# A change to a kernel

A Trainium2 kernel in raw Bass. Each change is traced through the code before it is run; then its result is given, and at the end why.

## The inputs

The reference program's inputs, by name, type and shape:

~~~text
L0_attn_x: float32 [8, 512, 256]
L0_attn_ln_w: float32 [256]
L0_attn_ln_b: float32 [256]
L0_attn_Wq: float32 [256, 256]
L0_attn_Wk: float32 [256, 256]
L0_attn_Wv: float32 [256, 512]
L0_attn_Wg: float32 [256, 512]
L0_attn_g_norm_w: float32 [128]
L0_attn_Wo: float32 [512, 256]
L0_ffn_wqkv: float32 [2, 256, 1536]
L0_ffn_q_scale: float32 [2, 64]
L0_ffn_k_scale: float32 [2, 64]
L0_ffn_wo: float32 [2, 512, 256]
L0_ffn_ln_g: float32 [2, 256]
L0_ffn_ln_b: float32 [2, 256]
L0_ffn_w1: float32 [2, 256, 1364]
L0_ffn_b1: float32 [2, 1364]
L0_ffn_w2: float32 [2, 682, 256]
L0_ffn_b2: float32 [2, 256]
L1_attn_W_DQ: float32 [256, 64]
L1_attn_W_UQ: float32 [64, 256]
L1_attn_W_QR: float32 [64, 128]
L1_attn_W_DKV: float32 [256, 64]
L1_attn_W_UK: float32 [64, 256]
L1_attn_W_UV: float32 [64, 256]
L1_attn_W_KR: float32 [256, 8]
L1_attn_W_O: float32 [256, 256]
L1_ffn_gate_w: float32 [256, 8]
L1_ffn_w1: float32 [8, 256, 1024]
L1_ffn_w2: float32 [8, 1024, 256]
~~~

## The kernel

This version passes the check below. Parts that the changes do not touch are left out, as marked.

~~~python
import concourse.bass as bass
from concourse import mybir
from contextlib import ExitStack
# ... lines 4 to 9 stand in the diff
P = 128
B, T, D = 8, 512, 256
NT = T // P
DC = D // P
# ... lines 14 to 16 left out
DEPTH, HEADS, DH, WINDOW = 2, 8, 64, 128
INNER = HEADS * DH
HID = 682
HCH = 120
NHC = 6
HSZ = [min(HCH, HID - HCH * c) for c in range(NHC)]
LH, LDH, LDR, LAT = 16, 16, 8, 64
LG = 4
# ... lines 25 to 30 stand in the diff
    else:
        j = [("curT", t) for t in range(NT)]
    j += [("v", t) for t in range(NT)]
    for t in range(NT):
# ... lines 35 to 38 left out
    j += [("S", u) for u in range(2 * NT)]
# ... lines 40 to 50 left out
def dve_jobs(l):
# ... lines 52 to 59 left out
    if l == 0:
        for t in range(NT):
            j += [("AT", t)] + ([("st", t)] if t < NT - 1 else []) + [("ro", t)]
    j += [("wo", t) for t in range(NT)]
    j += [("a", c) for c in range(NHC)]
    j += [("w2", t) for t in range(NT)]
    if l == 0:
        j += [("rout", t) for t in range(NT)]
    else:
        j += [("lat",), ("kr",)] + [("kc", g) for g in range(LG)] + [("lq", g) for g in range(LG)]
        for h in range(LH):
# ... lines 71 to 96 stand in the diff
    with ctx:
        def sb(name, shape, dt=F32):
            return ctx.enter_context(nc.sbuf_tensor(f"L{l}_{name}", shape, dt))
        def sem(name):
            return ctx.enter_context(nc.semaphore(f"L{l}_{name}"))
        W = {}
        first = (("rWqk", [P, DC, 512]), ("rWv", [P, DC, RV]), ("rWg", [P, DC, RV]), ("rWo", [P, RH, D]),
                 ("rln", [P, 2, DC]), ("rgn", [P, 1]), ("rC", [P, NT, 8, 32]), ("rS", [P, NT, 8, 2, 32]))
# ... lines 105 to 111 left out
        for n, shape in (second if l else first) + both + layer:
# ... lines 113 to 116 left out
        ident = sb("ident", [P, P])
# ... lines 118 to 121 left out
        x_tm = sb("x_tm", [P, NT, D])
        xn = sb("xn", [P, NT, D])
        cur = sb("cur", [P, NT, D])
        curT = sb("curT", [P, DC, T + 1])
# ... lines 126 to 132 left out
        s_tm = sb("s_tm", [P, NT, D])
# ... lines 134 to 159 left out
        hT = qkT.rearrange("p c n -> p (c n)")[:, 0:NHC * T].rearrange("p (c n) -> p c n", c=NHC)
# ... lines 161 to 166 left out
        rm1 = view(2 * T).rearrange("p (b n) -> p b n", b=2)
        rm2 = view(2 * T).rearrange("p (b n) -> p b n", b=2)
        latT = view(2 * T).rearrange("p (b n) -> p b n", b=2)
        aT = view(LG * T).rearrange("p (g n) -> p g n", g=LG)
# ... lines 171 to 176 stand in the diff
        ssq = sb("ssq", [P, NT, 16])
        rinv = sb("rinv", [P, NT, 16])
        mx = sb("mx", [P, 2 * NT, 4])
        rsum = sb("rsum", [P, 2 * NT, 4])
# ... lines 181 to 183 left out
        rd = sb("rd", [P, NT, LH])
        rt = sb("rt", [P, 8, NT, E])
        rt1 = sb("rt1", [P, 8, NT])
        pA = [ctx.enter_context(nc.psum_tensor(f"L{l}_pA{i}", [P, 1024], F32)) for i in range(2)]
        pD = [ctx.enter_context(nc.psum_tensor(f"L{l}_pD{i}", [P, 1024], F32)) for i in range(2)]
        loaded = sem("loaded")
        const_p = sem("const_p")
        const_v = sem("const_v")
        per_batch = []
        def bsem(name):
            s = sem(name)
            per_batch.append(s)
            return s
        x_in = bsem("x_in")
        mmA = bsem("mmA")
        outA = bsem("outA")
        mmD = bsem("mmD")
        outD = bsem("outD")
        v_step = bsem("v_step")
# ... lines 203 to 205 left out
        rstd = bsem("rstd")
# ... lines 207 to 218 left out
        shifted = [bsem(f"shifted{t}") for t in range(NT)]
        fin_silu = bsem("fin_silu")
        x1_rdy = bsem("x1_rdy")
        stores = bsem("stores")
# ... lines 223 to 229 stand in the diff
        block = ctx.enter_context(nc.Block())
        names = list(W)
        @block.sync
        def _(sp):
# ... lines 234 to 244 stand in the diff
                    if t == 0:
                        sp.dma_start(hB[0:1, 0, :], I["zrow"]).then_inc(shifted[t], 16)
                    else:
# ... lines 248 to 273 stand in the diff
            def slotA(name):
                k = AJ[name]
                assert k == na[0], (name, k, na[0])
                na[0] += 1
                if k >= 2:
                    pe.wait_ge(outA, k - 1)
                return pA[k % 2]
            def slotD(name):
                k = DJ[name]
                assert k == nd[0], (name, k, nd[0])
                nd[0] += 1
                if k >= 2:
                    pe.wait_ge(outD, k - 1)
                return pD[k % 2]
# ... lines 288 to 300 left out
            def latent_attention():
# ... lines 302 to 304 left out
                xT = lambda c: curT[:, c, 1:T + 1]
# ... lines 306 to 326 left out
                def values(g):
                    pe.wait_ge(masked, 4 * g + 4)
                    pe.wait_ge(outA, AJ["lv", NT - 1] + 1)
                    ps = slotA(("av", g))
                    for kt, off in ((0, 0), (1, 512), (2, 1024), (3, 896)):
                        for i in range(4):
                            last = nc.tensor.matmul(ps[32 * i:32 * i + 32, kt * P:T], Vaug[:, kt, 4 * g + i, :],
                                                    Pl[:, g % 2, i, off:off + T - kt * P], start=(kt == 0), stop=(kt == NT - 1))
                    last.then_inc(mmA, 1)
                for g in range(LG):
                    pe.wait_ge(lq_rdy, g + 1)
                    pe.wait_ge(outD, DJ["kc", g] + 1)
                    for i in range(4):
# ... lines 340 to 345 left out
                        score(ps[:, 896:1024], 3).then_inc(mmD, 1)
                        ps = slotD(("s2", 4 * g + i))
                        score(ps[:, 0:256], 2).then_inc(mmD, 1)
# ... lines 349 to 351 left out
                pe.wait_ge(outA, AJ["av", LG - 1] + 1)
                for t in range(NT):
# ... lines 354 to 356 left out
                    last.then_inc(mmD, 1)
                for t in range(NT):
                    pe.wait_ge(outD, DJ["aTM", t] + 1)
                    transposes(("attnT", t), lambda c: attn[:, t, c * P:(c + 1) * P], DC)
                for t in range(NT):
                    pe.wait_ge(outA, AJ["attnT", t] + 1)
                    ps = slotD(("lo", t))
                    project(ps[:, 0:D], lambda c: attnT[:, c, tile_cols(t)], lambda c: W["lWo"][:, c, :], DC).then_inc(mmD, 1)
# ... lines 365 to 370 stand in the diff
            with pe.Fori(0, B):
                for t in range(NT if l else 0):
                    if t == 0:
                        pe.wait_ge(x_in, 48)
                    transposes(("curT", t), lambda c: cur[:, t, c * P:(c + 1) * P], DC)
                for t in range(0 if l else NT):
                    pe.wait_ge(norm, t + 1)
                    transposes(("xT", t), lambda c: xn[:, t, c * P:(c + 1) * P], DC)
# ... lines 379 to 381 left out
                for t in range(NT):
                    pe.wait_ge(outA, AJ["curT" if l else "xT", t] + 1)
                    ps = slotD(("qk", t))
                    project(ps[:, 0:512], shifted_lhs(t), lambda c: W["wqkv"][:, c, 0:512], DC)
                    project(ps[:, 512:1024], shifted_lhs(t), lambda c: W["wqkv"][:, c, 512:1024], DC).then_inc(mmD, 1)
                    ps = slotA(("v", t))
                    project(ps[:, 0:512], shifted_lhs(t), lambda c: W["wqkv"][:, c, 1024:1536], DC).then_inc(mmA, 1)
                for t in range(NT):
                    if l == 0:
                        zl = lambda c: zT[:, c, tile_cols(t)]
                        pe.wait_ge(outA, AJ["zaT", t] + 1)
                        ps = slotD(("rqk", t))
                        project(ps[:, 0:512], zl, lambda c: W["rWqk"][:, c, :], DC).then_inc(mmD, 1)
# ... lines 395 to 490 left out
                for t in range(NT):
# ... lines 492 to 494 left out
                    rows = [min(HCH, HSZ[c] + (c == NHC - 1)) for c in range(NHC)]
                    project(ps[:, 0:D], lambda c: hT[0:rows[c], c, tile_cols(t)], lambda c: W["w2"][0:rows[c], c, :], NHC).then_inc(mmD, 1)
# ... lines 497 to 507 left out
        def _(act):
            na = [0]
            def take(name):
                k = AJ[name]
                assert k == na[0], (name, k, na[0])
                na[0] += 1
                act.wait_ge(mmA, k + 1)
                return pA[k % 2]
# ... lines 516 to 524 left out
            def latent_attention():
# ... lines 526 to 536 left out
                for g in range(LG):
                    for i in range(4):
                        act.wait_ge(outD, DJ["s2", 4 * g + i] + 1)
                        ph = Pl[:, g % 2, i, :]
# ... lines 541 to 552 left out
            with act.Fori(0, B):
# ... lines 554 to 607 left out
                act.sem_inc(arrive, 1)
                act.wait_ge(go["act"], 1)
                act.sem_clear(go["act"])
        @block.gpsimd
        def _(pool):
            n = [0]
            def step(ins):
                n[0] += 1
                ins.then_inc(p_const, 1)
                pool.wait_ge(p_const, n[0])
            step(nc.gpsimd.memset(ident[:], 0.0))
            step(nc.gpsimd.affine_select(out=ident[:], in_=ident[:], compare_op=ALU.not_equal, fill=1.0, base=0,
                                         pattern=[[-1, P]], channel_multiplier=1))
            step(nc.gpsimd.tensor_copy(identb[:], ident[:]))
            step(nc.gpsimd.memset(tri[:], 1.0))
            step(nc.gpsimd.affine_select(out=tri[:], in_=tri[:], compare_op=ALU.is_ge, fill=0.0, base=0,
                                         pattern=[[1, P]], channel_multiplier=-1))
            step(nc.gpsimd.memset(maskw[:], 0.0))
            step(nc.gpsimd.affine_select(out=maskw[:, 0, :], in_=maskw[:, 0, :], compare_op=ALU.is_ge, fill=-1e30, base=0,
                                         pattern=[[1, P]], channel_multiplier=-1))
            step(nc.gpsimd.affine_select(out=maskw[:, 1, :], in_=maskw[:, 1, :], compare_op=ALU.is_ge, fill=-1e30, base=0,
                                         pattern=[[-1, P]], channel_multiplier=1))
            step(nc.gpsimd.memset(half[:], -0.5))
# ... lines 631 to 636 stand in the diff
            def rsqrt_tile(k):
# ... lines 638 to 644 stand in the diff
                    pool.wait_ge(ssq_rdy, t + 1)
                    nc.gpsimd.tensor_tensor(rinv[:, t, :], ssq[:, t, :], half[:], ALU.pow)
                    nc.gpsimd.tensor_tensor(qk[:, t, :], qk[:, t, :], rot[:, t % 2, :], ALU.add).then_inc(rinv_rdy, 1)
                if l == 0:
                    for t in range(NT):
                        pool.wait_ge(outD, DJ["rqk", t] + 1)
                        nc.gpsimd.tensor_tensor(rqk[:, t, :], rqk[:, t, :], rot[:, t % 2, 0:512], ALU.add).then_inc(rqk_rdy, 1)
# ... lines 652 to 656 left out
                if l:
                    for t in range(NT):
                        rsqrt_tile(NT + t)
                    for g in range(LG):
                        pool.wait_ge(outD, DJ["lq", g] + 1)
                        nc.gpsimd.tensor_tensor(QT[:, g, :], rm1[:, g % 2, :], rm2[:, g % 2, :], ALU.add).then_inc(lq_rdy, 1)
                    for h in range(LH):
                        pool.wait_ge(lexp, h + 1)
                        ph = Pl[:, (h // 4) % 2, h % 4, :]
                        nc.gpsimd.tensor_tensor(ph[:, 0:P], ph[:, 0:P], tri[:], ALU.mult)
# ... lines 667 to 673 stand in the diff
        @block.vector
        def _(dve):
            nd, ns, nln = [0], [0], [0]
            def take(name):
                k = DJ[name]
                assert k == nd[0], (name, k, nd[0])
                nd[0] += 1
                dve.wait_ge(mmD, k + 1)
                return pD[k % 2]
            def step(ins):
                ns[0] += 1
                ins.then_inc(v_step, 1)
                dve.wait_ge(v_step, ns[0])
# ... lines 687 to 690 left out
            def ln_stats(t, parts):
# ... lines 692 to 695 left out
                nc.vector.tensor_scalar(ve[:, t:t + 1], mv[:, t, 1:2], EPS, None, ALU.add).then_inc(var_rdy, 1)
            def ln_apply(t, parts, out):
                dve.wait_ge(rstd, nln[0] + 1)
# ... lines 699 to 703 left out
            def latent_attention():
# ... lines 705 to 722 left out
                for g in range(LG):
# ... lines 724 to 727 left out
                    nc.vector.tensor_tensor(rm2[:, g % 2, :], ps[:, T:2 * T], W["lsin"][:], ALU.mult).then_inc(outD, 1)
                for h in range(LH):
                    g = h // 4
                    if g >= 2 and h % 4 == 0:
                        dve.wait_ge(mmA, AJ["av", g - 2] + 1)
                    ph = Pl[:, g % 2, h % 4, :]
                    ps = take(("s1", h))
                    nc.vector.tensor_scalar(ph[:, 0:1024], ps[:], 80.0, -80.0, ALU.min, ALU.max).then_inc(outD, 1)
                    ps = take(("s2", h))
                    nc.vector.tensor_scalar(ph[:, 1024:1280], ps[:, 0:256], 80.0, -80.0, ALU.min, ALU.max).then_inc(outD, 1)
                for t in range(NT):
# ... lines 739 to 741 left out
                    nc.vector.tensor_tensor(heads(attn[:, t, :], LH), pv[:, :, 0:LDH], per_head(rd[:, t, :], LDH), ALU.mult).then_inc(outD, 1)
                for t in range(NT):
                    ps = take(("lo", t))
                    nc.vector.tensor_copy(s2[:, t, :], ps[:, 0:D]).then_inc(outD, 1)
                ps = take(("rt",))
                lg = ps[:, 0:NT * E].rearrange("p (t e) -> p t e", t=NT)
                wide = lambda ap: ap.unsqueeze(2).broadcast_to((P, NT, E))
                step(nc.vector.tensor_reduce(rt1[:, 0], lg, AX.X, ALU.max))
                nc.vector.tensor_tensor(rt[:, 0], lg, wide(rt1[:, 0]), ALU.subtract).then_inc(outD, 1)
                dve.wait_ge(a_step, 1)
# ... lines 752 to 773 stand in the diff
                nc.vector.tensor_tensor(Ct[:, t], W["fC"][:, t], W["qks"][:, 0], ALU.mult)
                last = nc.vector.tensor_tensor(St[:, t], W["fS"][:, t], W["qks"][:, 1], ALU.mult)
            if l == 0:
                last = nc.vector.tensor_scalar(W["rWo"][:], W["rWo"][:], W["rgn"][:, 0:1], None, ALU.mult)
            last.then_inc(const_v, 1)
            dve.wait_ge(const_v, 1)
            with dve.Fori(0, B):
                dve.wait_ge(x_in, 48 if l else 16)
# ... lines 782 to 791 left out
                def scale_qk(t):
                    dve.wait_ge(rinv_rdy, t + 1)
                    nc.vector.tensor_tensor(heads(qk[:, t, :], 16), heads(qk[:, t, :], 16), per_head(rinv[:, t, :], DH), ALU.mult).then_inc(qk_rdy, 1)
# ... lines 795 to 829 left out
                        nc.vector.tensor_reduce(mx[:, u, :], heads(pA[AJ["S", u] % 2][:], 4)[:, :, lo:256], AX.X, ALU.max, negate=True).then_inc(mx_rdy, 1)
# ... lines 831 to 848 left out
                if l == 0:
                    def gate(t):
# ... lines 851 to 878 left out
                for t in range(NT):
                    ps = take(("wo", t))
                    nc.vector.tensor_tensor(cur[:, t, :], ps[:, 0:D], stream[:, t, :], ALU.add).then_inc(outD, 1)
# ... lines 882 to 887 left out
                for c in range(NHC):
                    n = HSZ[c]
                    ps = take(("a", c))
                    dve.wait_ge(outA, AJ["g", c] + 1)
                    nc.vector.scalar_tensor_tensor(out=hT[0:n, c, :], in0=ps[0:n, 0:T], scalar=W["b1"][0:n, 0, c:c + 1], in1=gl[0:n, c % 2, :],
                                                   op0=ALU.add, op1=ALU.mult).then_inc(outD, 1)
                for t in range(NT):
                    ps = take(("w2", t))
                    nc.vector.tensor_tensor(cur[:, t, :], ps[:, 0:D], cur[:, t, :], ALU.add).then_inc(outD, 1)
                if l == 0:
                    for t in range(NT):
                        ps = take(("rout", t))
                        nc.vector.tensor_tensor(s_tm[:, t, :], ps[:, 0:D], xn[:, t, :], ALU.add).then_inc(outD, 1)
                if l:
                    latent_attention()
# ... lines 903 to 985 stand in the diff
                            pe.wait_ge(trc, w)
                        for c in range(FC):
                            last = nc.tensor.transpose(pt[:, c * P:(c + 1) * P], h[:, w % 2, c * P:(c + 1) * P], ident[:])
                        last.then_inc(tr, 1)
# ... lines 990 to 1077 stand in the diff
    ang = (np.arange(T, dtype=f)[:, None] * inv.astype(f)).astype(np.float64)
    gamma = 1.0 - 2.0 ** (-5.0 - np.arange(RH))
    rC = np.zeros((T, 8, 32))
    rS = np.zeros((T, 8, 2, 32))
# ... lines 1082 to 1090 left out
    base = (hi.astype(np.float64) + 0.4 * DH) / (1.4 * DH)
# ... lines 1092 to 1111 left out
def arrange(a):
# ... lines 1113 to 1126 left out
    w2 = np.zeros((HCH, DEPTH, NHC, D), np.float32)
# ... lines 1128 to 1161 left out
def kernel(**inputs):
# ... lines 1163 to 1169 left out
    ins = {k: nc.dram_tensor(f"in_{k}", v.shape, _mybir.dt.from_np(v.dtype), kind="ExternalInput").ap() for k, v in arrays.items()}
# ... lines 1171 to 1174 left out
~~~

## The check

Each version is built for the chip and then run in the instruction-level simulator with its race detector on. The run must end, and the outputs must be finite and agree with the reference within bounds. A version can fail by a data race, a semaphore race, a deadlock, NaN or inf, wrong values, a read of memory that it has not written, or a refusal by the build. The simulator fills memory that was never written with NaN and refuses most reads of bytes that still belong to an earlier tile.

## Change 1, to the kernel above

~~~diff
--- before.py
+++ after.py
@@ -4,6 +4,7 @@
 import numpy as np
 F32 = mybir.dt.float32
 BF16 = mybir.dt.bfloat16
+I32 = mybir.dt.int32
 ALU = mybir.AluOpType
 ACT = mybir.ActivationFunctionType
 AX = mybir.AxisListType
@@ -25,6 +26,11 @@
 SQ24 = float(np.sqrt(np.float32(LDH + LDR)))
 E, F = 8, 1024
 FC = F // P
+TOPK = 2
+REG = B * T + P
+NTILES = (B * T * TOPK + E * (P - 1)) // P + 1
+UNROLL = 12
+assert NTILES % UNROLL == 0
 def act_jobs(l):
     if l == 0:
         j = [("xT", t) for t in range(NT)] + [("zaT", t) for t in range(NT)]
@@ -71,26 +77,30 @@
             j += [("s1", h), ("s2", h)]
         j += [("aTM", t) for t in range(NT)]
         j += [("lo", t) for t in range(NT)]
-        j += [("rt",)]
+        j += [("rt",), ("rank",)]
     return j
 def place(h):
     return 2 * (h % 2) + h // 2
 def build(nc, I, O):
     x_d = I["x"].rearrange("b (t p) c -> b p t c", p=P)
     out_d = O.rearrange("b (t p) c -> (b t) p c", p=P)
-    scratch = lambda n, s: nc.dram_tensor(n, s, F32, kind="Internal").ap()
-    x1_s = scratch("x1_s", [B, P, NT, D])
-    s2_s = scratch("s2_s", [B, P, NT, D])
-    cw_s = scratch("cw_s", [B, P, NT, E])
-    x1T_s = scratch("x1T_s", [B, P, NT, DC, P])
-    moe_s = scratch("moe_s", [B * NT, P, D])
-    cur_s = scratch("cur_s", [B, P, NT, D])
-    s_s = scratch("s_s", [B, P, NT, D])
-    block_layer(nc, I, 0, x_d, cur_s, s_s, x1_s, s2_s, cw_s, x1T_s)
-    block_layer(nc, I, 1, x_d, cur_s, s_s, x1_s, s2_s, cw_s, x1T_s)
-    block_moe(nc, I, x1T_s, cw_s, moe_s)
-    block_out(nc, x1_s, s2_s, moe_s, out_d)
-def block_layer(nc, I, l, x_d, cur_s, s_s, x1_s, s2_s, cw_s, x1T_s):
+    scratch = lambda n, s, dt=F32: nc.dram_tensor(n, s, dt, kind="Internal").ap()
+    S = {
+        "cur": scratch("cur_s", [B, P, NT, D]),
+        "s": scratch("s_s", [B, P, NT, D]),
+        "x1": scratch("x1_s", [B, P, NT, D]),
+        "s2": scratch("s2_s", [B, P, NT, D]),
+        "route": scratch("route_s", [B, P, 4, NT]),
+        "count": scratch("count_s", [P, E]),
+        "rows": scratch("rows_s", [E * REG + P, D]),
+        "tile": scratch("tile_s", [P, 3, E]),
+        "y": scratch("y_s", [NTILES * P, D]),
+    }
+    block_layer(nc, I, 0, x_d, S)
+    block_layer(nc, I, 1, x_d, S)
+    block_moe(nc, I, S)
+    block_out(nc, S, out_d)
+def block_layer(nc, I, l, x_d, S):
     AJ = {n: i for i, n in enumerate(act_jobs(l))}
     DJ = {n: i for i, n in enumerate(dve_jobs(l))}
     ctx = ExitStack()
@@ -171,6 +181,15 @@
         if l:
             Vaug = sb("Vaug", [P, NT, LH, 32])
             iota8 = sb("iota8", [P, NT, E])
+            region = sb("region", [P, NT, E])
+            before = sb("before", [P, P])
+            ones = sb("ones", [P, P])
+            zrows = sb("zrows", [P, D])
+            counts = sb("counts", [P, NT + 1, E])
+            counts_i = sb("counts_i", [P, E], I32)
+            route = sb("route", [P, 4, NT])
+            rows_i = sb("rows_i", [P, 2 * NT], I32)
+            zero_in = sem("zero_in")
         attn = z
         attnT = zT
         s2 = s_tm
@@ -223,7 +242,9 @@
         lq_rdy = bsem("lq_rdy")
         lexp = bsem("lexp")
         masked = bsem("masked")
-        cw_rdy = bsem("cw_rdy")
+        chosen = bsem("chosen")
+        rows_rdy = bsem("rows_rdy")
+        scattered = sem("scattered")
         arrive = bsem("arrive")
         p_const = sem("p_const")
         go = {e: sem("go_" + e) for e in ("pe", "act", "dve", "pool")}
@@ -234,11 +255,13 @@
             for n in names:
                 sp.dma_start(W[n][:], source[n]).then_inc(loaded, 16)
             sp.wait_ge(const_v, 1)
+            if l:
+                sp.dma_start(S["rows"][E * REG:E * REG + P, :], zrows[:]).then_inc(zero_in, 16)
             with sp.Fori(0, B) as b:
                 sp.dma_start(x_tm[:], x_d[b]).then_inc(x_in, 16)
                 if l:
-                    sp.dma_start(cur[:], cur_s[b]).then_inc(x_in, 16)
-                    sp.dma_start(s_tm[:], s_s[b]).then_inc(x_in, 16)
+                    sp.dma_start(cur[:], S["cur"][b]).then_inc(x_in, 16)
+                    sp.dma_start(s_tm[:], S["s"][b]).then_inc(x_in, 16)
                 for t in range(NT):
                     sp.wait_ge(outD, DJ["wo", t] + 1)
                     sp.dma_start(hB[1:P, t, :], cur[0:P - 1, t, P:D]).then_inc(shifted[t], 16)
@@ -248,26 +271,29 @@
                         sp.dma_start(hB[0:1, t, :], cur[P - 1:P, t - 1, P:D]).then_inc(shifted[t], 16)
                 if l == 0:
                     sp.wait_ge(outD, DJ["w2", NT - 1] + 1)
-                    sp.dma_start(cur_s[b], cur[:]).then_inc(stores, 16)
+                    sp.dma_start(S["cur"][b], cur[:]).then_inc(stores, 16)
                     sp.wait_ge(outD, DJ["rout", NT - 1] + 1)
-                    sp.dma_start(s_s[b], s_tm[:]).then_inc(stores, 16)
+                    sp.dma_start(S["s"][b], s_tm[:]).then_inc(stores, 16)
                     sp.wait_ge(stores, 32)
                 else:
                     sp.wait_ge(x1_rdy, NT)
-                    sp.dma_start(x1_s[b], x_tm[:]).then_inc(stores, 16)
-                    for t in range(NT):
-                        sp.wait_ge(outA, AJ["x1T", t] + 1)
-                        sp.dma_start(x1T_s[b][:, t], curT[:, :, 1 + P * t:1 + P * (t + 1)]).then_inc(stores, 16)
+                    sp.dma_start(S["x1"][b], x_tm[:]).then_inc(stores, 16)
                     sp.wait_ge(outD, DJ["lo", NT - 1] + 1)
-                    sp.dma_start(s2_s[b], s2[:]).then_inc(stores, 16)
-                    sp.wait_ge(cw_rdy, 1)
-                    sp.dma_start(cw_s[b], rt[:, 7]).then_inc(stores, 16)
-                    sp.wait_ge(stores, 16 * (3 + NT))
+                    sp.dma_start(S["s2"][b], s2[:]).then_inc(stores, 16)
+                    sp.wait_ge(outD, DJ["rank",] + 1)
+                    sp.dma_start(S["route"][b], route[:]).then_inc(stores, 16)
+                    sp.wait_ge(stores, 16 * 3)
                 sp.wait_ge(arrive, 4)
                 for s in per_batch:
                     sp.sem_clear(s)
                 for g in go.values():
                     sp.sem_inc(g, 1)
+            if l:
+                sp.dma_start(S["count"], counts[:, 0, :]).then_inc(zero_in, 16)
+                for e in range(E):
+                    end = sp.value_load(counts_i[0:1, e:e + 1], min_val=0, max_val=B * T)
+                    sp.dma_start(S["rows"][bass.ds(end + e * REG, P), :], zrows[:]).then_inc(zero_in, 16)
+                sp.wait_ge(zero_in, 16 * (E + 2))
         @block.tensor
         def _(pe):
             na, nd = [0], [0]
@@ -365,6 +391,11 @@
                 ps = slotD(("rt",))
                 for t in range(NT):
                     last = project(ps[:, t * E:(t + 1) * E], lambda c: curT[:, c, 1 + t * P:1 + (t + 1) * P], lambda c: W["gw"][:, c, :], DC)
+                last.then_inc(mmD, 1)
+                pe.wait_ge(chosen, 1)
+                ps = slotD(("rank",))
+                for i, m in enumerate((before, ones)):
+                    last = nc.tensor.matmul(ps[:, i * NT * E:(i + 1) * NT * E], m[:], rt[:, 3].rearrange("p t e -> p (t e)"), start=True, stop=True)
                 last.then_inc(mmD, 1)
             pe.wait_ge(loaded, 16 * len(names))
             pe.wait_ge(const_v, 1)
@@ -631,6 +662,12 @@
             if l:
                 for e in range(E):
                     step(nc.gpsimd.memset(iota8[:, :, e:e + 1], float(E - e)))
+                    step(nc.gpsimd.memset(region[:, :, e:e + 1], float(e * REG)))
+                step(nc.gpsimd.memset(ones[:], 1.0))
+                step(nc.gpsimd.memset(zrows[:], 0.0))
+                step(nc.gpsimd.memset(counts[:], 0.0))
+                step(nc.gpsimd.affine_select(out=before[:], in_=ones[:], compare_op=ALU.is_ge, fill=0.0, base=-1,
+                                             pattern=[[1, P]], channel_multiplier=-1))
                 step(nc.gpsimd.memset(Vaug[:], 0.0))
                 step(nc.gpsimd.memset(Vaug[:, :, :, LDH:LDH + 1], 1.0))
             nc.gpsimd.memset(curT[:, :, 0:1], 0.0).then_inc(const_p, 1)
@@ -638,7 +675,7 @@
                 pool.wait_ge(var_rdy, k + 1)
                 t = k % NT
                 nc.gpsimd.tensor_tensor(rs[:, t:t + 1], ve[:, t:t + 1], half[:, 0:1], ALU.pow).then_inc(rstd, 1)
-            with pool.Fori(0, B):
+            with pool.Fori(0, B) as b:
                 for k in range(0 if l else 2 * NT):
                     rsqrt_tile(k)
                 for t in range(NT):
@@ -667,7 +704,16 @@
                         nc.gpsimd.tensor_tensor(ph[:, 512:640], ph[:, 512:640], tri[:], ALU.mult)
                         pair = ph[:, 896:1152].rearrange("p (a n) -> p a n", a=2)
                         nc.gpsimd.tensor_tensor(pair, pair, tri[:].unsqueeze(1).broadcast_to((P, 2, P)), ALU.mult).then_inc(masked, 1)
-                pool.wait_ge(masked, LH) if l else pool.wait_ge(rstd, 3 * NT)
+                if l:
+                    pool.wait_ge(rows_rdy, 1)
+                    for k in range(TOPK):
+                        for t in range(NT):
+                            nc.gpsimd.indirect_dma_start(out=S["rows"], out_offset=bass.IndirectOffsetOnAxis(ap=rows_i[:, k * NT + t:k * NT + t + 1], axis=0),
+                                                         in_=xn[:, t, :], in_offset=None).then_inc(scattered, 16)
+                    pool.wait_ge(masked, LH)
+                    pool.wait_ge(scattered, b * (16 * TOPK * NT) + 16 * TOPK * NT)
+                else:
+                    pool.wait_ge(rstd, 3 * NT)
                 pool.sem_inc(arrive, 1)
                 pool.wait_ge(go["pool"], 1)
                 pool.sem_clear(go["pool"])
@@ -752,22 +798,33 @@
                 step(nc.vector.tensor_reduce(rt1[:, 1], rt[:, 1], AX.X, ALU.add))
                 step(nc.vector.reciprocal(rt1[:, 2], rt1[:, 1]))
                 step(nc.vector.tensor_tensor(rt[:, 2], rt[:, 1], wide(rt1[:, 2]), ALU.mult))
-                for k in range(2):
-                    step(nc.vector.tensor_reduce(rt1[:, 3], rt[:, 2], AX.X, ALU.max))
-                    step(nc.vector.tensor_tensor(rt[:, 3], rt[:, 2], wide(rt1[:, 3]), ALU.is_equal))
+                for k in range(TOPK):
+                    best = rt1[:, 3 + k]
+                    step(nc.vector.tensor_reduce(best, rt[:, 2], AX.X, ALU.max))
+                    step(nc.vector.tensor_tensor(rt[:, 3], rt[:, 2], wide(best), ALU.is_equal))
                     step(nc.vector.tensor_tensor(rt[:, 4], rt[:, 3], iota8[:], ALU.mult))
-                    step(nc.vector.tensor_reduce(rt1[:, 4], rt[:, 4], AX.X, ALU.max))
-                    step(nc.vector.tensor_tensor(rt[:, 5 + k], iota8[:], wide(rt1[:, 4]), ALU.is_equal))
+                    step(nc.vector.tensor_reduce(rt1[:, 5], rt[:, 4], AX.X, ALU.max))
+                    step(nc.vector.tensor_tensor(rt[:, 5 + k], iota8[:], wide(rt1[:, 5]), ALU.is_equal))
                     if k == 0:
-                        step(nc.vector.tensor_tensor(rt[:, 7], rt[:, 5], wide(rt1[:, 3]), ALU.mult))
-                        step(nc.vector.tensor_copy(rt1[:, 5], rt1[:, 3]))
                         step(nc.vector.scalar_tensor_tensor(out=rt[:, 2], in0=rt[:, 5], scalar=-4.0, in1=rt[:, 2], op0=ALU.mult, op1=ALU.add))
-                step(nc.vector.tensor_tensor(rt[:, 6], rt[:, 6], wide(rt1[:, 3]), ALU.mult))
-                step(nc.vector.tensor_tensor(rt[:, 7], rt[:, 7], rt[:, 6], ALU.add))
-                step(nc.vector.tensor_tensor(rt1[:, 6], rt1[:, 5], rt1[:, 3], ALU.add))
+                nc.vector.tensor_tensor(rt[:, 3], rt[:, 5], rt[:, 6], ALU.add).then_inc(chosen, 1)
+                step(nc.vector.tensor_tensor(rt1[:, 6], rt1[:, 3], rt1[:, 4], ALU.add))
                 step(nc.vector.reciprocal(rt1[:, 7], rt1[:, 6]))
-                nc.vector.tensor_tensor(rt[:, 7], rt[:, 7], wide(rt1[:, 7]), ALU.mult).then_inc(cw_rdy, 1)
-                dve.wait_ge(cw_rdy, 1)
+                step(nc.vector.tensor_tensor(route[:, 2:4, :], rt1[:, 3:5], rt1[:, 7:8].broadcast_to((P, 2, NT)), ALU.mult))
+                ps = take(("rank",))
+                rank = ps[:, 0:NT * E].rearrange("p (t e) -> p t e", t=NT)
+                total = ps[:, NT * E:2 * NT * E].rearrange("p (t e) -> p t e", t=NT)
+                for t in range(NT):
+                    step(nc.vector.tensor_tensor(counts[:, t + 1], total[:, t], counts[:, t], ALU.add))
+                step(nc.vector.tensor_tensor(rt[:, 1], rank, counts[:, 0:NT], ALU.add))
+                step(nc.vector.tensor_tensor(rt[:, 2], rt[:, 1], region[:], ALU.add))
+                for k in range(TOPK):
+                    step(nc.vector.tensor_tensor(rt[:, 4], rt[:, 2], rt[:, 5 + k], ALU.mult))
+                    step(nc.vector.tensor_reduce(route[:, k, :], rt[:, 4], AX.X, ALU.add))
+                nc.vector.tensor_copy(rows_i[:], route[:, 0:2, :].rearrange("p k t -> p (k t)")).then_inc(rows_rdy, 1)
+                step(nc.vector.tensor_copy(counts[:, 0], counts[:, NT]))
+                nc.vector.tensor_copy(counts_i[:], counts[:, 0]).then_inc(outD, 1)
+                dve.wait_ge(outD, DJ["rank",] + 1)
             dve.wait_ge(loaded, 16 * len(names))
             dve.wait_ge(const_p, 1)
             for t in range(NT):
@@ -903,83 +960,131 @@
                 dve.sem_inc(arrive, 1)
                 dve.wait_ge(go["dve"], 1)
                 dve.sem_clear(go["dve"])
-def block_moe(nc, I, x1T_s, cw_s, moe_s):
+def block_moe(nc, I, S):
     ctx = ExitStack()
     with ctx:
         def sb(name, shape, dt=F32):
-            return ctx.enter_context(nc.sbuf_tensor(name, shape, dt))
+            return ctx.enter_context(nc.sbuf_tensor("m_" + name, shape, dt))
         def sem(name):
-            return ctx.enter_context(nc.semaphore(name))
-        w1 = sb("m_w1", [P, E, DC, F])
-        w2 = sb("m_w2", [P, E, FC, D])
-        ident = sb("m_ident", [P, P])
-        xT = sb("m_xT", [P, DC, P])
-        cw = sb("m_cw", [P, E])
-        h = sb("m_h", [P, 2, F])
-        hT = sb("m_hT", [P, 2, F])
-        acc = sb("m_acc", [P, 2, D])
-        ph = [ctx.enter_context(nc.psum_tensor(f"mh{i}", [P, F], F32)) for i in range(2)]
-        pt = ctx.enter_context(nc.psum_tensor("mt", [P, F], F32))
-        py = [ctx.enter_context(nc.psum_tensor(f"my{i}", [P, 512], F32)) for i in range(2)]
-        wl = sem("m_wl")
-        idr = sem("m_idr")
-        zero = sem("m_zero")
-        per_tile = []
+            return ctx.enter_context(nc.semaphore("m_" + name))
+        w1 = sb("w1", [P, E, DC, F])
+        w2 = sb("w2", [P, E, FC, D])
+        ident = sb("ident", [P, P])
+        xin = sb("xin", [P, UNROLL, D])
+        xT = sb("xT", [P, 2, DC, P])
+        h = sb("h", [P, 2, F])
+        hT = sb("hT", [P, 2, F])
+        y = sb("y", [P, 2, D])
+        cnt = sb("cnt", [P, E])
+        k128 = sb("k128", [P, B * T // P])
+        full = sb("full", [P, E, B * T // P])
+        tl = sb("tl", [P, E])
+        end = sb("end", [P, E + 1])
+        jot = sb("jot", [P, NTILES])
+        past = sb("past", [P, NTILES, E])
+        tmp = sb("tmp", [P, NTILES, E])
+        ex = sb("ex", [P, NTILES])
+        start = sb("start", [P, NTILES])
+        row = sb("row", [P, 2, NTILES])
+        ex_i = sb("ex_i", [P, NTILES], I32)
+        row_i = sb("row_i", [P, NTILES], I32)
+        shift = sb("shift", [P, 3, E])
+        ph = [ctx.enter_context(nc.psum_tensor(f"m_ph{i}", [P, F], F32)) for i in range(2)]
+        pt = ctx.enter_context(nc.psum_tensor("m_pt", [P, F], F32))
+        px = ctx.enter_context(nc.psum_tensor("m_px", [P, 512], F32))
+        py = ctx.enter_context(nc.psum_tensor("m_py", [P, 512], F32))
+        wl = sem("wl")
+        cl = sem("cl")
+        const = sem("const")
+        p_const = sem("p_const")
+        v_step = sem("v_step")
+        table = sem("table")
+        t_out = sem("t_out")
+        per_loop = []
         def bsem(name):
             s = sem(name)
-            per_tile.append(s)
+            per_loop.append(s)
             return s
-        xin = bsem("m_xin")
-        up = bsem("m_up")
-        gel = bsem("m_gel")
-        tr = bsem("m_tr")
-        trc = bsem("m_trc")
-        dn = bsem("m_dn")
-        ac = bsem("m_ac")
-        st = bsem("m_st")
-        arrive = bsem("m_arrive")
-        go = {e: sem("m_go_" + e) for e in ("pe", "act", "dve")}
+        xl = [bsem(f"xl{u}") for u in range(UNROLL)]
+        xt = bsem("xt")
+        xtc = bsem("xtc")
+        up = bsem("up")
+        gel = bsem("gel")
+        tr = bsem("tr")
+        trc = bsem("trc")
+        dn = bsem("dn")
+        yc = bsem("yc")
+        st = [bsem(f"st{i}") for i in range(2)]
+        arrive = bsem("arrive")
+        go = {e: sem("go_" + e) for e in ("pe", "act", "dve")}
         block = ctx.enter_context(nc.Block())
-        NTILES = B * NT
+        NK = B * T // P
         @block.gpsimd
         def _(pool):
-            nc.gpsimd.memset(ident[:], 0.0).then_inc(zero, 1)
-            pool.wait_ge(zero, 1)
-            nc.gpsimd.affine_select(out=ident[:], in_=ident[:], compare_op=ALU.not_equal, fill=1.0, base=0,
-                                    pattern=[[-1, P]], channel_multiplier=1).then_inc(idr, 1)
+            n = [0]
+            def step(ins):
+                n[0] += 1
+                ins.then_inc(p_const, 1)
+                pool.wait_ge(p_const, n[0])
+            step(nc.gpsimd.memset(ident[:], 0.0))
+            step(nc.gpsimd.affine_select(out=ident[:], in_=ident[:], compare_op=ALU.not_equal, fill=1.0, base=0,
+                                         pattern=[[-1, P]], channel_multiplier=1))
+            step(nc.gpsimd.iota(k128[:], [[P, NK]], base=0, channel_multiplier=0, allow_small_or_imprecise_dtypes=True))
+            step(nc.gpsimd.iota(shift[:, 1], [[REG, E]], base=0, channel_multiplier=0, allow_small_or_imprecise_dtypes=True))
+            nc.gpsimd.iota(jot[:], [[1, NTILES]], base=0, channel_multiplier=0, allow_small_or_imprecise_dtypes=True).then_inc(const, 1)
         @block.sync
         def _(sp):
+            sp.dma_start(cnt[:], S["count"]).then_inc(cl, 16)
             for e in range(E):
                 sp.dma_start(w1[:, e], I["m_w1"][e]).then_inc(wl, 16)
                 sp.dma_start(w2[:, e], I["m_w2"][e]).then_inc(wl, 16)
-            with sp.Fori(0, B) as b:
-                for t in range(NT):
-                    sp.dma_start(xT[:], x1T_s[b][:, t]).then_inc(xin, 16)
-                    sp.dma_start(cw[:], cw_s[b][:, t]).then_inc(xin, 16)
-                    sp.wait_ge(ac, E)
-                    sp.dma_start(moe_s[b * NT + t], acc[:, (E - 1) % 2, :]).then_inc(st, 16)
-                    sp.wait_ge(st, 16)
-                    sp.wait_ge(arrive, 3)
-                    for s in per_tile:
-                        sp.sem_clear(s)
-                    for g in go.values():
-                        sp.sem_inc(g, 1)
+            sp.wait_ge(table, 1)
+            sp.dma_start(S["tile"], shift[:]).then_inc(t_out, 16)
+            with sp.Fori(0, NTILES // UNROLL) as it:
+                for u in range(UNROLL):
+                    r = sp.value_load(row_i[0:1, bass.ds(it * UNROLL + u, 1)], min_val=0, max_val=E * REG)
+                    sp.dma_start(xin[:, u, :], S["rows"][bass.ds(r, P), :]).then_inc(xl[u], 16)
+                for u in range(UNROLL):
+                    sp.wait_ge(yc, u + 1)
+                    sp.dma_start(S["y"][bass.ds((it * UNROLL + u) * P, P), :], y[:, u % 2, :]).then_inc(st[u % 2], 16)
+                for i in range(2):
+                    sp.wait_ge(st[i], 16 * UNROLL // 2)
+                sp.wait_ge(arrive, 3)
+                for s in per_loop:
+                    sp.sem_clear(s)
+                for g in go.values():
+                    sp.sem_inc(g, 1)
+            sp.wait_ge(t_out, 16)
         @block.tensor
         def _(pe):
             pe.wait_ge(wl, 32 * E)
-            pe.wait_ge(idr, 1)
-            with pe.Fori(0, NTILES):
-                pe.wait_ge(xin, 32)
-                for u in range(E + 2):
-                    if u < E:
+            pe.wait_ge(const, 1)
+            pe.wait_ge(table, 1)
+            with pe.Fori(0, NTILES // UNROLL) as it:
+                e = [None] * UNROLL
+                def transpose_x(u):
+                    pe.wait_ge(xl[u], 16)
+                    if u >= 1:
+                        pe.wait_ge(xtc, u)
+                    for c in range(DC):
+                        last = nc.tensor.transpose(px[:, c * P:(c + 1) * P], xin[:, u, c * P:(c + 1) * P], ident[:])
+                    last.then_inc(xt, 1)
+                transpose_x(0)
+                for u in range(UNROLL + 2):
+                    if u < UNROLL:
+                        e[u] = pe.value_load(ex_i[0:1, bass.ds(it * UNROLL + u, 1)], min_val=0, max_val=E - 1)
+                        pe.wait_ge(xtc, u + 1)
                         if u >= 2:
                             pe.wait_ge(gel, u - 1)
                         for c in range(DC):
                             for n in range(2):
-                                last = nc.tensor.matmul(ph[u % 2][:, n * 512:(n + 1) * 512], xT[:, c, :], w1[:, u, c, n * 512:(n + 1) * 512],
+                                last = nc.tensor.matmul(ph[u % 2][:, n * 512:(n + 1) * 512], xT[:, u % 2, c, :],
+                                                        w1[:, bass.ds(e[u], 1), c, n * 512:(n + 1) * 512],
                                                         start=(c == 0), stop=(c == DC - 1))
                         last.then_inc(up, 1)
-                    if 1 <= u <= E:
+                    if u + 1 < UNROLL:
+                        transpose_x(u + 1)
+                    if 1 <= u <= UNROLL:
                         w = u - 1
                         pe.wait_ge(gel, w + 1)
                         if w >= 1:
@@ -990,88 +1095,165 @@
                     if u >= 2:
                         w = u - 2
                         pe.wait_ge(trc, w + 1)
-                        if w >= 2:
-                            pe.wait_ge(ac, w - 1)
+                        if w >= 1:
+                            pe.wait_ge(yc, w)
                         for c in range(FC):
-                            last = nc.tensor.matmul(py[w % 2][:, 0:D], hT[:, w % 2, c * P:(c + 1) * P], w2[:, w, c, :], start=(c == 0), stop=(c == FC - 1))
+                            last = nc.tensor.matmul(py[:, 0:D], hT[:, w % 2, c * P:(c + 1) * P], w2[:, bass.ds(e[w], 1), c, :],
+                                                    start=(c == 0), stop=(c == FC - 1))
                         last.then_inc(dn, 1)
                 pe.sem_inc(arrive, 1)
                 pe.wait_ge(go["pe"], 1)
                 pe.sem_clear(go["pe"])
         @block.scalar
         def _(act):
-            with act.Fori(0, NTILES):
-                for w in range(E):
-                    act.wait_ge(up, w + 1)
-                    if w >= 2:
-                        act.wait_ge(tr, w - 1)
-                    nc.scalar.activation(h[:, w % 2, :], ph[w % 2][:], ACT.Gelu).then_inc(gel, 1)
-                act.wait_ge(gel, E)
+            with act.Fori(0, NTILES // UNROLL):
+                for u in range(UNROLL + 2):
+                    if u < UNROLL:
+                        act.wait_ge(up, u + 1)
+                        if u >= 2:
+                            act.wait_ge(tr, u - 1)
+                        nc.scalar.activation(h[:, u % 2, :], ph[u % 2][:], ACT.Gelu).then_inc(gel, 1)
+                    if u >= 2:
+                        w = u - 2
+                        act.wait_ge(dn, w + 1)
+                        if w >= 2:
+                            act.wait_ge(st[w % 2], 16 * (w // 2))
+                        nc.scalar.copy(y[:, w % 2, :], py[:, 0:D]).then_inc(yc, 1)
+                act.wait_ge(yc, UNROLL)
                 act.sem_inc(arrive, 1)
                 act.wait_ge(go["act"], 1)
                 act.sem_clear(go["act"])
         @block.vector
         def _(dve):
-            with dve.Fori(0, NTILES):
-                dve.wait_ge(xin, 32)
-                for u in range(E + 1):
-                    if u < E:
-                        dve.wait_ge(tr, u + 1)
+            n = [0]
+            def step(ins):
+                n[0] += 1
+                ins.then_inc(v_step, 1)
+                dve.wait_ge(v_step, n[0])
+            by_expert = lambda ap: ap.unsqueeze(1).broadcast_to((P, NTILES, E))
+            dve.wait_ge(const, 1)
+            dve.wait_ge(cl, 16)
+            step(nc.vector.tensor_tensor(full[:], cnt[:].unsqueeze(2).broadcast_to((P, E, NK)), k128[:].unsqueeze(1).broadcast_to((P, E, NK)), ALU.is_gt))
+            step(nc.vector.tensor_reduce(tl[:], full[:], AX.X, ALU.add))
+            step(nc.vector.memset(end[:, 0:1], 0.0))
+            for e in range(E):
+                step(nc.vector.tensor_tensor(end[:, e + 1:e + 2], end[:, e:e + 1], tl[:, e:e + 1], ALU.add))
+            step(nc.vector.tensor_tensor(past[:], jot[:].unsqueeze(2).broadcast_to((P, NTILES, E)), by_expert(end[:, 1:E + 1]), ALU.is_ge))
+            step(nc.vector.tensor_reduce(ex[:], past[:], AX.X, ALU.add))
+            step(nc.vector.tensor_tensor(tmp[:], past[:], by_expert(tl[:]), ALU.mult))
+            step(nc.vector.tensor_reduce(start[:], tmp[:], AX.X, ALU.add))
+            step(nc.vector.tensor_tensor(start[:], jot[:], start[:], ALU.subtract))
+            step(nc.vector.tensor_scalar(row[:, 0], ex[:], float(REG), None, ALU.mult))
+            step(nc.vector.scalar_tensor_tensor(out=row[:, 1], in0=start[:], scalar=float(P), in1=row[:, 0], op0=ALU.mult, op1=ALU.add))
+            step(nc.vector.tensor_scalar(row_i[:], row[:, 1], float(E * REG), None, ALU.min))
+            step(nc.vector.tensor_scalar(ex_i[:], ex[:], float(E - 1), None, ALU.min))
+            step(nc.vector.tensor_scalar(shift[:, 2], end[:, 0:E], float(P), None, ALU.mult))
+            nc.vector.tensor_tensor(shift[:, 0], shift[:, 2], shift[:, 1], ALU.subtract).then_inc(table, 1)
+            with dve.Fori(0, NTILES // UNROLL):
+                for u in range(UNROLL + 1):
+                    if u < UNROLL:
+                        dve.wait_ge(xt, u + 1)
                         if u >= 2:
-                            dve.wait_ge(dn, u - 1)
-                        nc.vector.tensor_copy(hT[:, u % 2, :], pt[:]).then_inc(trc, 1)
+                            dve.wait_ge(up, u - 1)
+                        nc.vector.tensor_copy(xT[:, u % 2, :, :].rearrange("p c n -> p (c n)"), px[:, 0:D]).then_inc(xtc, 1)
                     if u >= 1:
                         w = u - 1
-                        dve.wait_ge(dn, w + 1)
-                        if w == 0:
-                            nc.vector.tensor_scalar(acc[:, 0, :], py[0][:, 0:D], cw[:, 0:1], None, ALU.mult).then_inc(ac, 1)
-                        else:
-                            dve.wait_ge(ac, w)
-                            nc.vector.scalar_tensor_tensor(out=acc[:, w % 2, :], in0=py[w % 2][:, 0:D], scalar=cw[:, w:w + 1], in1=acc[:, 1 - w % 2, :],
-                                                           op0=ALU.mult, op1=ALU.add).then_inc(ac, 1)
+                        dve.wait_ge(tr, w + 1)
+                        if w >= 2:
+                            dve.wait_ge(dn, w - 1)
+                        nc.vector.tensor_copy(hT[:, w % 2, :], pt[:]).then_inc(trc, 1)
+                dve.wait_ge(trc, UNROLL)
                 dve.sem_inc(arrive, 1)
                 dve.wait_ge(go["dve"], 1)
                 dve.sem_clear(go["dve"])
-def block_out(nc, x1_s, s2_s, moe_s, out_d):
+def block_out(nc, S, out_d):
     ctx = ExitStack()
     with ctx:
         def sb(name, shape, dt=F32):
-            return ctx.enter_context(nc.sbuf_tensor(name, shape, dt))
+            return ctx.enter_context(nc.sbuf_tensor("o_" + name, shape, dt))
         def sem(name):
-            return ctx.enter_context(nc.semaphore(name))
-        y = [sb(f"o_y{b}", [P, NT, D]) for b in range(B)]
-        s = [sb(f"o_s{b}", [P, NT, D]) for b in range(B)]
-        x = [sb(f"o_x{b}", [P, NT, D]) for b in range(B)]
-        fetched = [sem(f"o_in{b}") for b in range(B)]
-        gate = sem("o_gate")
-        prod = sem("o_prod")
-        sums = sem("o_sum")
-        stored = sem("o_st")
+            return ctx.enter_context(nc.semaphore("o_" + name))
+        NB = 2
+        yk = [sb(f"y{b}", [P, TOPK, NT, D]) for b in range(B)]
+        s = [sb(f"s{i}", [P, NT, D]) for i in range(NB)]
+        x = [sb(f"x{i}", [P, NT, D]) for i in range(NB)]
+        gated = [sb(f"g{i}", [P, NT, D]) for i in range(NB)]
+        shift = sb("shift", [P, 3, E])
+        route = sb("route", [P, B, 4, NT])
+        rows = sb("rows", [P, B, 2 * NT])
+        over = sb("over", [P, B, 2 * NT])
+        step_e = sb("step_e", [P, E])
+        rows_i = sb("rows_i", [P, B, 2 * NT], I32)
+        fetched = [sem(f"in{b}") for b in range(B)]
+        gathered = [sem(f"gath{b}") for b in range(B)]
+        tables_in = sem("tables_in")
+        v_step = sem("v_step")
+        rows_rdy = sem("rows_rdy")
+        mixed = sem("mixed")
+        gate = sem("gate")
+        sums = sem("sum")
+        stored = [sem(f"st{i}") for i in range(NB)]
         block = ctx.enter_context(nc.Block())
-        moe_v = moe_s.rearrange("(b t) p c -> b p t c", t=NT)
         out_v = out_d.rearrange("(b t) p c -> b p t c", t=NT)
         @block.sync
         def _(sp):
+            sp.dma_start(shift[:], S["tile"]).then_inc(tables_in, 16)
+            sp.dma_start(route[:], S["route"].rearrange("b p k t -> p b k t")).then_inc(tables_in, 16)
+            for b in range(B + NB):
+                if b >= NB:
+                    sp.wait_ge(sums, b - NB + 1)
+                    sp.dma_start(out_v[b - NB], x[b % NB][:]).then_inc(stored[b % NB], 16)
+                if b < B:
+                    if b >= NB:
+                        sp.wait_ge(stored[b % NB], 16 * (b // NB))
+                    sp.dma_start(s[b % NB][:], S["s2"][b]).then_inc(fetched[b], 16)
+                    sp.dma_start(x[b % NB][:], S["x1"][b]).then_inc(fetched[b], 16)
+            for i in range(NB):
+                sp.wait_ge(stored[i], 16 * B // NB)
+        @block.gpsimd
+        def _(pool):
+            pool.wait_ge(rows_rdy, 1)
             for b in range(B):
-                sp.dma_start(y[b][:], moe_v[b]).then_inc(fetched[b], 16)
-                sp.dma_start(s[b][:], s2_s[b]).then_inc(fetched[b], 16)
-                sp.dma_start(x[b][:], x1_s[b]).then_inc(fetched[b], 16)
-            for b in range(B):
-                sp.wait_ge(sums, b + 1)
-                sp.dma_start(out_v[b], x[b][:]).then_inc(stored, 16)
-            sp.wait_ge(stored, 16 * B)
+                for k in range(TOPK):
+                    for t in range(NT):
+                        nc.gpsimd.indirect_dma_start(out=yk[b][:, k, t, :], out_offset=None, in_=S["y"],
+                                                     in_offset=bass.IndirectOffsetOnAxis(ap=rows_i[:, b, k * NT + t:k * NT + t + 1], axis=0))\
+                            .then_inc(gathered[b], 16)
         @block.scalar
         def _(act):
             for b in range(B):
-                act.wait_ge(fetched[b], 48)
-                nc.scalar.activation(y[b][:], y[b][:], ACT.Silu).then_inc(gate, 1)
+                act.wait_ge(mixed, b + 1)
+                nc.scalar.activation(gated[b % NB][:], yk[b][:, 0], ACT.Silu).then_inc(gate, 1)
         @block.vector
         def _(dve):
+            n = [0]
+            def step(ins):
+                n[0] += 1
+                ins.then_inc(v_step, 1)
+                dve.wait_ge(v_step, n[0])
+            dve.wait_ge(tables_in, 32)
+            step(nc.vector.tensor_tensor(step_e[:, 1:E], shift[:, 0, 1:E], shift[:, 0, 0:E - 1], ALU.subtract))
+            step(nc.vector.tensor_scalar(rows[:], route[:, :, 0:2, :].rearrange("p b k t -> p b (k t)"), shift[:, 0, 0:1], None, ALU.add))
+            for e in range(1, E):
+                step(nc.vector.tensor_scalar(over[:], route[:, :, 0:2, :].rearrange("p b k t -> p b (k t)"), float(e * REG), step_e[:, e:e + 1], ALU.is_ge, ALU.mult))
+                step(nc.vector.tensor_tensor(rows[:], rows[:], over[:], ALU.add))
+            nc.vector.tensor_copy(rows_i[:], rows[:]).then_inc(rows_rdy, 1)
+            def mix(b):
+                dve.wait_ge(gathered[b], 16 * TOPK * NT)
+                for t in range(NT):
+                    step(nc.vector.tensor_scalar(yk[b][:, 0, t, :], yk[b][:, 0, t, :], route[:, b, 2, t:t + 1], None, ALU.mult))
+                for t in range(NT):
+                    last = nc.vector.scalar_tensor_tensor(out=yk[b][:, 0, t, :], in0=yk[b][:, 1, t, :], scalar=route[:, b, 3, t:t + 1], in1=yk[b][:, 0, t, :],
+                                                          op0=ALU.mult, op1=ALU.add)
+                last.then_inc(mixed, 1)
+            mix(0)
             for b in range(B):
+                if b + 1 < B:
+                    mix(b + 1)
                 dve.wait_ge(gate, b + 1)
-                nc.vector.tensor_tensor(y[b][:], y[b][:], s[b][:], ALU.mult).then_inc(prod, 1)
-                dve.wait_ge(prod, b + 1)
-                nc.vector.tensor_tensor(x[b][:], x[b][:], y[b][:], ALU.add).then_inc(sums, 1)
+                dve.wait_ge(fetched[b], 32)
+                step(nc.vector.tensor_tensor(gated[b % NB][:], gated[b % NB][:], s[b % NB][:], ALU.mult))
+                nc.vector.tensor_tensor(x[b % NB][:], x[b % NB][:], gated[b % NB][:], ALU.add).then_inc(sums, 1)
 def tables():
     f = np.float32
     inv = 1.0 / 10000.0 ** (np.arange(0, RDK, 2, dtype=np.float64) / RDK)
~~~

### Trace

1. Hunks in order.
- Constants: I32, TOPK=2, REG=4096+128=4224, NTILES, UNROLL=12.
- `dve_jobs(1)` gains ("rank",). Scratch becomes dict S (route, count, rows, tile, y).
- Layer 1 gains region, before, ones, zrows, counts, counts_i, route, rows_i and the semaphores zero_in, chosen, rows_rdy, scattered.
- SP drops the x1T stores, stores route, and zero-pads `S["rows"]` after the loop.
- PE adds two rank matmuls. Pool adds constants and 8 indirect scatters per batch. DVE routing is rewritten.
- `block_moe` runs 72 tiles of 128 sorted rows with a register-chosen expert.
- `block_out` gathers two rows per token, mixes them, and double-buffers s, x and gated.

2. Tile count. (8192 + 8·127)//128 + 1 = 71 + 1 = 72, and 72 % 12 = 0. The sum of ceilings is at most 71, so every real tile exists.

3. Top-2. For k=0 best = rt1[:,3], for k=1 rt1[:,4]; rt1[:,5] is scratch. rt[:,5] and rt[:,6] are the one-hots. The k=0 branch subtracts 4 from the winner in rt[:,2], so k=1 finds the runner-up. Weights are `rt1[:, 3:5]` times `rt1[:, 7:8]` broadcast over (P,2,NT); shapes fit, and each dependent op is behind a `step`.

4. Rank. `before` keeps 1 where j - p - 1 >= 0, so row j of `before`ᵀ·mask counts p < j. `ones` gives totals in every partition. Columns 0:32 and 32:64 lie in one bank; does the second start=True harm the first? The Trainium skill's PSUM page says first_mm clears bits, not data, and nothing accumulates afterwards, so the first result stands. PE waits `chosen` for rt[:,3], and rt[:,3] is not rewritten in that batch. `before` is ready through const_p → const_v.

5. PSUM slot. The job order ends rt, rank in both DJ and PE. `slotD` waits outD >= k-1, which is the last "lo", the previous user of that buffer. DVE's rank increment of outD comes after all PSUM reads have stepped. Each op has only one PSUM input.

6. Counts. For t=0..3, counts[t+1] = total[t] + counts[t]; the rank adds counts[0:4]; afterwards counts[0] takes counts[4]. The memset starts it at 0 and it is not reset per batch, so batch 7 continues from batch 6. rt[:,2] adds e·4224, and the masked sum gives row k. The maximum is below 33792, exact in fp32.

7. Scatter. Pool waits rows_rdy, then issues 8 DMAs, each +16, so 128 per batch. The wait is b·128+128; `scattered` is not in per_batch, so values run 128, 256, ..., 1024. Do several DMAs on one semaphore allow an early pass? Only the full total is awaited, and the next batch issues after it, so every increment is required. Rows are unique within one DMA, as ranks differ. xn and rows_i are rewritten only after `arrive`, which follows that wait.

8. Is xn the data that curT held? The x1T transposes are in left-out lines, as is the second normalisation. The pool's `rsqrt_tile(NT + t)` just before the latent part fits an xn written from x1, but the printed lines do not settle it.

9. Cleared semaphores. chosen is waited by PE before arrive, rows_rdy by pool, outD rank by SP. `stores` counts x1, s2, route = 48, matching 16*3. The removed outA wait guarded only the removed stores.

10. Padding. After batch 7, SP has passed outD rank, whose increment sits on the counts_i write, so value_load reads the final counts. Scatters are complete through arrive. Zero rows cover e·4224+cnt to +128, at most (e+1)·4224. The tail at 33792..33919 is written before the loop from zrows, behind const_v, and no scatter row touches it. zero_in gets 1+1+8 = 10 = E+2.

11. MoE tables. `full` counts k with 128k < cnt, the ceiling. `end` is the prefix, `ex` the number of ends passed, `start` the tile within its expert. Example with tl = (3,2,...): j=4 gives ex=1, start=4-3=1, row=4224+128. Past the total, ex=8 and min gives 33792, the zero tail; ex_i is 7. A last partial tile reads under 128 rows past cnt, all zeroed. shift[0] = 128·end[e] - 4224e. `table` follows every stepped write; shift[:,1] comes from pool through const.

12. Memory. PSUM: ph 8192 + pt 4096 + px 2048 + py 2048 = 16384 bytes, exactly full and legal. SBUF: 131072 for weights, 12288 for xin and about 27 KiB more, well below 208 KiB. Layer 1 grows by under 3 KiB; its total cannot be formed.

13. MoE first trips. PE: xt=1, needs xtc 1, up=1, xt=2; u=1: xtc 2, up=2, xt=3, gel 1, tr=1. DVE: xtc=2, then tr 1 → trc=1, then xt 3 with up>=1 → xtc=3. PE u=2: xtc 3, gel 1, up=3, xt=4, gel 2 and trc 1, tr=2, then trc 1, dn=1. ACT u=2: up 3, tr 1, gel=3, then dn 1 → yc=1. PE u=3 needs xtc 4 (DVE has tr 2, up 2) and, for w=1, yc 1. No cycle.

14. Middle u=6: ph[0] waits gel 5, its last reader; DVE xT[0] waits up 5; hT[1] for w=5 waits dn 4, meaning w=3; ACT h[0] waits tr 5; px waits xtc, pt trc 5, py yc. All slots are covered. Last: PE u=13 does w=11, ACT the same, DVE stops at u=12 with trc=12.

15. Stores. y[w%2] at w=2 waits st[0] >= 16, at w=10 80; the following store on that semaphore needs that yc, so one is in flight. The final wait is 96 each. xl[u] has one DMA per trip, awaited by PE before arrive. SP's next loads into xin follow yc=12.

16. Register operands. `w1[:, bass.ds(e[u], 1), c, ...]` has shape [P,1,512] against an output of [P,512]. Element counts agree and dim 0 still steps one row; whether the builder demands equal ranks is not printed. PE keeps e[u] until u+2, so a few registers live at once.

17. block_out rows. rows = route + shift[0][0] + steps for each e·4224 passed, giving route + shift[0][e]. All 9216 y rows are written. gathered[b] waits 8·16=128. Weights are route[:, b, 2] and 3, matching k=0 and 1.

18. block_out buffers. Does ACT overwrite gated[0] at b=2 early? It waits mixed 3, which DVE raises in mix(2), issued after batch 0's add and behind stepped ops; the VectorE queue is strict FIFO, and mix's `step` waits complete before it. s[0] and x[0] reload after sums 1 and stored[0] >= 16. Finals are 64 each, from four stores. In mix, the in-place scale is stepped before the add.

19. Weighing. No race, miscount or unwritten read turned up. The riskiest access is the dynamic read of `S["rows"]` past each expert's count, closed by the zero-row stores after the last batch and `sp.wait_ge(zero_in, 16 * (E + 2))`. What remains is the hidden source of xn and builder acceptance of the dynamic operand. The forecast is a pass.

Verdict before the run: it passes the check (chance of passing: 80 in 100).

### Result

The version passed the check.

## Why change 1 passed

A near version failed with a semaphore race:

~~~text
SemaphoreRace: Activation (I-4916) waits for semaphore $216 m_st >= 16, which can be met by SP (I-3549) (incremented it to 16) and also by SP (I-3557) (incremented it to 32): on hardware the wait may pass after either.
~~~

From that version to this one:

~~~diff
--- before.py
+++ after.py
@@ -1015,5 +1015,5 @@
         dn = bsem("dn")
         yc = bsem("yc")
-        st = bsem("st")
+        st = [bsem(f"st{i}") for i in range(2)]
         arrive = bsem("arrive")
         go = {e: sem("go_" + e) for e in ("pe", "act", "dve")}
@@ -1047,6 +1047,7 @@
                 for u in range(UNROLL):
                     sp.wait_ge(yc, u + 1)
-                    sp.dma_start(S["y"][bass.ds((it * UNROLL + u) * P, P), :], y[:, u % 2, :]).then_inc(st, 16)
-                sp.wait_ge(st, 16 * UNROLL)
+                    sp.dma_start(S["y"][bass.ds((it * UNROLL + u) * P, P), :], y[:, u % 2, :]).then_inc(st[u % 2], 16)
+                for i in range(2):
+                    sp.wait_ge(st[i], 16 * UNROLL // 2)
                 sp.wait_ge(arrive, 3)
                 for s in per_loop:
@@ -1117,5 +1118,5 @@
                         act.wait_ge(dn, w + 1)
                         if w >= 2:
-                            act.wait_ge(st, 16 * (w - 1))
+                            act.wait_ge(st[w % 2], 16 * (w // 2))
                         nc.scalar.copy(y[:, w % 2, :], py[:, 0:D]).then_inc(yc, 1)
                 act.wait_ge(yc, UNROLL)
@@ -1192,5 +1193,5 @@
         gate = sem("gate")
         sums = sem("sum")
-        stored = sem("st")
+        stored = [sem(f"st{i}") for i in range(NB)]
         block = ctx.enter_context(nc.Block())
         out_v = out_d.rearrange("(b t) p c -> b p t c", t=NT)
@@ -1202,11 +1203,12 @@
                 if b >= NB:
                     sp.wait_ge(sums, b - NB + 1)
-                    sp.dma_start(out_v[b - NB], x[b % NB][:]).then_inc(stored, 16)
+                    sp.dma_start(out_v[b - NB], x[b % NB][:]).then_inc(stored[b % NB], 16)
                 if b < B:
                     if b >= NB:
-                        sp.wait_ge(stored, 16 * (b - NB + 1))
+                        sp.wait_ge(stored[b % NB], 16 * (b // NB))
                     sp.dma_start(s[b % NB][:], S["s2"][b]).then_inc(fetched[b], 16)
                     sp.dma_start(x[b % NB][:], S["x1"][b]).then_inc(fetched[b], 16)
-            sp.wait_ge(stored, 16 * B)
+            for i in range(NB):
+                sp.wait_ge(stored[i], 16 * B // NB)
         @block.gpsimd
         def _(pool):
~~~

The place most easily broken is the reuse of the two `y` slots in `block_moe`. ACT writes `y[:, w % 2, :]` while SP's earlier store from that slot may still be reading it.

In the near version every store raised one `st`, and ACT at w=2 waited `act.wait_ge(st, 16 * (w - 1))`, that is 16. By then yc had reached 2, so the stores of tiles 0 and 1 could both be in flight. The message says this: `m_st >= 16` can be met by I-3549 or by I-3557. These are likely the stores for u=0 and u=1. The Trainium skill's DMA page gives the same rule: a DMA's 16 engines finish independently, so two DMAs in flight on one semaphore can fill the count together, and each slot in flight needs its own semaphore. Slot 0 could then be overwritten while its store still reads it.

The passing version raises `st[u % 2]` and waits `act.wait_ge(st[w % 2], 16 * (w // 2))`. At w=2 only tile 0's store can raise `st[0]`. Tile 2's store needs yc=3, which ACT raises after that wait. At w=10 the wait is 80, five stores, and the sixth needs yc=11. The loop ends at 96 per semaphore. The deciding rule comes from the message and that page; a chip run is not run.

The trace in hindsight. Step 15 decided it: it counted 16 at w=2 and 80 at w=10 and showed one store in flight per semaphore. Step 7 applied the same question to `scattered`, where only the full total is awaited. Step 12 is false in "about 27 KiB more": beside `w1`, `w2` and `xin` the tensors take 28964 bytes per partition, about 28.3 KiB, which is still far below the limit. Step 8 rested on left-out lines for the contents of `xn`, and step 16 left the builder's acceptance of `w1[:, bass.ds(e[u], 1), c, ...]` open. The pass settles both for the build and the simulator only.

To carry over. When a change adds double-buffered DMA stores whose completion frees a slot, list the stores that can be in flight at each partial wait; if one that the wait does not count can raise the same semaphore, and is ordered neither after the wait nor after the increments that the wait counts, the wait does not identify the slot, and each slot needs its own semaphore or such an order, or the wait has to take the full total of the stores in flight.
